# A change to a kernel

A Trainium2 kernel in raw Bass. Each change is traced through the code before it is run; then its result is given, and at the end why.

## The kernel

This version passes the check below. Parts that the changes do not touch are left out, as marked.

~~~python
from contextlib import ExitStack
import numpy as np
import concourse.bass as bass
from concourse import mybir
F32 = mybir.dt.float32
F32R = mybir.dt.float32r
F16 = mybir.dt.float16
BF16 = mybir.dt.bfloat16
I32 = mybir.dt.int32
U32 = mybir.dt.uint32
ALU = mybir.AluOpType
ACT = mybir.ActivationFunctionType
AX = mybir.AxisListType.X
P = 128
EPS = 1e-5
ONE = 1
# ... lines 17 to 20 left out
def attention_phase(nc, sems, x, w_attn, b_attn, w_proj, b_proj, x1_dram, cleared=()):
    B, T, C = x.shape
    H, D = 16, 32
    KC = C // P
    QT = T // P
    G = H // 4
    SCALE = float(D) ** -0.5
    AUX = 3 * D
    VW = 3 * D + 1
# ... lines 30 to 56 left out
    before = []
# ... lines 58 to 62 left out
    with ExitStack() as ctx:
        def sb(name, shape, dt):
            return ctx.enter_context(nc.sbuf_tensor(f"attn_{name}", shape, dt))
        def sem(name):
            return sems.enter_context(nc.semaphore(f"attn_{name}"))
        w_hi = sb("w_hi", [P, KC, 3 * C], F32R)
        w_lo = sb("w_lo", [P, KC, 3 * C], F32R)
# ... lines 70 to 91 left out
        ident = sb("ident", [P, P], F32)
# ... lines 93 to 99 left out
        stats = sb("stats", [P, QT, 6], F32)
        mv = sb("mv", [P, QT, 2], F32)
        veps = sb("veps", [P, QT], F32)
        powm = sb("powm", [P, QT], F32)
        zero = sb("zero", [P, C], F32)
        rstd = sb("rstd", [P, QT], F32)
        psS = ctx.enter_context(nc.psum_tensor("psS", [P, 3, 512], F32))
        psE = ctx.enter_context(nc.psum_tensor("psE", [P, 3, 512], F32))
        psO = ctx.enter_context(nc.psum_tensor("psO", [P, 512], F32))
        psT = ctx.enter_context(nc.psum_tensor("psT", [P, 512], F32))
# ... lines 110 to 139 left out
        stats_done = sem("stats_done")
        mv_done = sem("mv_done")
        veps_done = sem("veps_done")
        rstd_done = sem("rstd_done")
# ... lines 144 to 232 left out
        def _(pe):
            pe.wait_ge(consts_ready, 6)
            pe.wait_ge(zero_ready, 6)
            with pe.Fori(0, B) as b:
# ... lines 237 to 243 left out
                def products(out, lhs, rhs):
                    n = 0
                    for a, c in ((0, 0), (0, 1), (1, 0)):
                        for k in range(KC):
                            last = pe.matmul(out, lhs[a](k), rhs[c](k), start=(n == 0), stop=(n == 3 * KC - 1))
                            n += 1
                    return last
                for s in steps:
# ... lines 252 to 295 left out
                    elif kind == "P2":
# ... lines 297 to 302 left out
                        for j in range(QT):
                            bk, c0 = E_AT[j]
                            width = (QT - j) * P
                            pe.matmul(psE[:, bk, c0:c0 + width], k[0:AUX + 4, i, j * P:(j + 1) * P],
                                      q[0:AUX + 4, i, j * P:T], start=True, stop=True)
                            last = pe.matmul(psE[:, bk, c0:c0 + P], ident_b[:], mask_kq[:],
                                             start=False, stop=True, skip_group_check=True)
                        last.then_inc(e_full, 1)
                    elif kind == "PV":
# ... lines 312 to 317 left out
                        for t in range(QT):
                            for j in range(t + 1):
                                c0 = P_OFF[j] + (t - j) * P
                                for m, part in enumerate((p_hi, p_lo)):
                                    last = pe.matmul(psO[:, t * VW:(t + 1) * VW], part[:, n % 2, c0:c0 + P],
# ... lines 323 to 325 left out
                    elif kind == "Y":
# ... lines 327 to 329 left out
                        for k in range(KC):
                            last = pe.transpose(out[:, k * P:(k + 1) * P], y[:, i, k * P:(k + 1) * P], ident[:])
# ... lines 332 to 339 left out
        def _(act):
# ... lines 341 to 347 left out
            with act.Fori(0, B) as b:
                for s in steps:
# ... lines 350 to 355 left out
                    elif kind in ("Q", "K"):
# ... lines 357 to 359 left out
                        act.activation(ch_hi[:, qk, :], bank[bank_of[n]], ACT.Identity,
                                       bias=bqk[:, qk * G + s[1]:qk * G + s[1] + 1]).then_inc(sh_high, 1)
# ... lines 362 to 390 left out
        def _(dve):
# ... lines 392 to 402 left out
            with dve.Fori(0, B) as b:
                hi_n = 0
                for s in steps:
# ... lines 406 to 426 left out
                    elif kind == "P1":
# ... lines 428 to 432 left out
                        for t in range(QT):
                            bk, c0 = S_AT[t]
                            last = dve.tensor_reduce(rowmax[:, g % 2, t, i:i + 1], psS[:, bk, c0:c0 + (t + 1) * P], AX, ALU.max)
# ... lines 436 to 440 left out
                    elif kind == "PV":
# ... lines 442 to 449 left out
                        dve.tensor_tensor(y[:, :, m * D:(m + 1) * D], ysum[:],
                                          rsum[:, m % 2, :].unsqueeze(2).broadcast_to([P, QT, D]), ALU.mult).then_inc(y_done, 1)
                    elif kind == "Y":
                        dve.tensor_tensor(yT_lo[s[1] % 2], bank[bank_of[n]].rearrange("p (k t) -> p k t", k=KC),
                                          yT_hi[s[1] % 2].bitcast(F32), ALU.subtract).then_inc(sh_free, 1)
                    elif kind == "PR":
# ... lines 456 to 460 left out
                        dve.tensor_tensor(z[:, i, :], bank[bank_of[n]], x_res[:, i % 2, :], ALU.add).then_inc(sh_free, 1)
                        dve.wait_ge(sh_free, ONE + b * NSH + n + 1)
                        dve.bn_stats(stats[:, i, :], z[:, i, :]).then_inc(stats_done, 1)
                dve.wait_ge(stats_done, ONE + (b + 1) * QT)
                dve.memset(veps[:], EPS).then_inc(veps_done, 1)
                for i in range(QT):
                    dve.bn_aggr(mv[:, i, :], stats[:, i, :]).then_inc(mv_done, 1)
                dve.wait_ge(mv_done, (b + 1) * QT)
                dve.wait_ge(veps_done, b * 2 + 1)
                dve.tensor_tensor(veps[:], veps[:], mv[:, :, 1], ALU.add).then_inc(veps_done, 1)
                dve.wait_ge(rstd_done, b + 1)
                for i in range(QT):
                    dve.tensor_scalar(z[:, i, :], z[:, i, :], mv[:, i, 0:1], rstd[:, i:i + 1],
                                      ALU.subtract, ALU.mult).then_inc(x1_done, 1)
# ... lines 475 to 485 stand in the diff
    N, C = x_dram.shape
    NT = N // P
    KC = C // P
    chosen = ctx_w is not None
    if chosen:
        E, F, TOP = ctx_w.shape[0], ctx_w.shape[1], 1
    else:
        E, F, TOP = experts[0].shape[0], experts[0].shape[2], 2
    FC = -(-F // P)
    rows = [min(P, F - f * P) for f in range(FC)]
# ... lines 496 to 501 stand in the diff
        FS = shared[0].shape[1]
        CH = FS // P
        RW = E + 1
    with ExitStack() as outer:
        def sb(name, shape, dt, ctx=outer):
            return ctx.enter_context(nc.sbuf_tensor(f"{tag}_{name}", shape, dt))
        def sem(name):
            return sems.enter_context(nc.semaphore(f"{tag}_{name}"))
        acc = sb("acc", [P, NT, C], F32)
        pos = [sb(f"pos{k}", [P, NT], U32) for k in range(TOP)]
        coef = [sb(f"coef{k}", [P, NT], F32) for k in range(TOP)]
        ident = sb("ident", [P, P], F32)
# ... lines 514 to 521 stand in the diff
            iota_s = sb("iota_s", [1, NS + AHEAD], F32, ctx)
            below = sb("below", [P, P], BF16, ctx)
            ones = sb("ones", [P, P], BF16, ctx)
            sel = [sb(f"sel{k}", [P, NT, E], F32, ctx) for k in range(TOP)]
            sel_b = sb("sel_b", [P, NT, E], BF16, ctx)
            pre = sb("pre", [P, NT + 1, E], F32, ctx)
            posf = sb("posf", [P, NT, E], F32, ctx)
            picked = sb("picked", [P, NT, E], F32, ctx)
# ... lines 530 to 535 left out
            past = sb("past", [1, NS + AHEAD, E - 1], F32, ctx)
            tabf = sb("tabf", [1, 3, NS + AHEAD], F32, ctx)
            if chosen:
                tid = sb("tid", [P, NT], I32, ctx)
                above = sb("above", [P, E + 1, NT], F32, ctx)
                craw = sb("craw", [P, 2, KC, C], F32, ctx)
            else:
# ... lines 543 to 553 left out
                before = sb("before", [P, E, E], F32, ctx)
# ... lines 555 to 560 left out
                silu = sb("silu", [P, 512], F32, ctx)
                h_f = sb("h_f", [P, 512], F32, ctx)
                h_hi = sb("h_hi", [P, 2, 512], F32R, ctx)
                h_lo = sb("h_lo", [P, 2, 512], F32R, ctx)
            psT = ctx.enter_context(nc.psum_tensor(f"{tag}_psT", [P, 2, 512], F32))
            psR = ctx.enter_context(nc.psum_tensor(f"{tag}_psR", [P, 512], F32))
            psG = ctx.enter_context(nc.psum_tensor(f"{tag}_psG", [P, 512], F32))
            psU = ctx.enter_context(nc.psum_tensor(f"{tag}_psU", [P, 512], F32))
            psY = ctx.enter_context(nc.psum_tensor(f"{tag}_psY", [P, 2, 512], F32))
# ... lines 570 to 575 left out
            t_high = sem("t_high")
            t_free = sem("t_free")
# ... lines 578 to 583 left out
            if not chosen:
# ... lines 585 to 593 left out
                up_full = sem("up_full")
# ... lines 595 to 598 left out
                y_full = sem("y_full")
                y_added = sem("y_added")
            block = ctx.enter_context(nc.Block())
            def chunks(eng, body):
# ... lines 603 to 607 left out
            def _(sp):
# ... lines 609 to 620 left out
                else:
# ... lines 622 to 629 left out
                    def body(t, c):
                        n = (2 * t + c + 1) % CH
                        sp.wait_ge(sl_done, ONE + 2 * t + c)
                        load(n, (c + 1) % 2)
# ... lines 634 to 636 left out
            def _(pool):
# ... lines 638 to 652 left out
                if not chosen:
# ... lines 654 to 657 left out
                pool.wait_ge(pos_done, TOP)
                for q in range(NB):
                    pool.wait_ge(x_in[q], 16)
                for t in range(NT):
                    for k in range(TOP):
                        pool.indirect_dma_start(out=sorted_x, out_offset=bass.IndirectOffsetOnAxis(ap=pos[k][:, t:t + 1], axis=0),
                                                in_=acc[:, t, :], in_offset=None).then_inc(scattered[t // BT], 16)
                for q in range(NB):
                    pool.wait_ge(scattered[q], 16 * BT * TOP)
            @block.tensor
            def _(pe):
                def counts(pe):
                    pe.wait_ge(sel_done, 1)
                    s = sel_b[:].rearrange("p t e -> p (t e)")
                    pe.matmul(psR[:, 0:NT * E], below[:], s, start=True, stop=True)
                    pe.matmul(psR[:, 256:256 + NT * E], ones[:], s, start=True, stop=True).then_inc(count_full, 1)
                pe.wait_ge(const_done, 5)
# ... lines 675 to 686 stand in the diff
                else:
                    for t in range(NT):
                        if t % BT == 0:
                            pe.wait_ge(x_in[t // BT], 16)
                        if t >= 2:
                            pe.wait_ge(t_free, t - 1)
                        for k in range(KC):
                            last = pe.transpose(psT[:, t % 2, k * P:(k + 1) * P], acc[:, t, k * P:(k + 1) * P], ident[:])
                        last.then_inc(t_full, 1)
                    pe.wait_ge(wr_done, 2)
                    pe.wait_ge(t_free, NT)
                    for q in range(NB):
                        if q:
                            pe.wait_ge(logit_read, q)
                        products(pe, psG[0:RW, :], [lambda k: wr_hi[:, k, :], lambda k: wr_lo[:, k, :]],
# ... lines 702 to 706 left out
                        for i in range(BT):
                            last = pe.transpose(psR[:, i * RW:(i + 1) * RW], lgT[:, i * P:(i + 1) * P], ident[0:RW, 0:RW])
                        last.then_inc(lg_full, 1)
                    pe.wait_ge(lg_done, NB)
                    gates, ups = [psG, psT[:, 0, :]], [psU, psT[:, 1, :]]
                    def up(t, c, q):
                        slot, g = c % 2, c * NB + q
                        pe.wait_ge(hf_done, ONE + t * 2 * NB + max(g - 1, 0))
                        xs = [lambda k: xT_hi[:, k, q * 512:(q + 1) * 512], lambda k: xT_lo[:, k, q * 512:(q + 1) * 512]]
                        for m, bank in ((0, gates[g % 2]), (1, ups[g % 2])):
                            last = products(pe, bank[:, :], [lambda k: s_hi[:, slot, m, k * P:(k + 1) * P],
                                                             lambda k: s_lo[:, slot, m, k * P:(k + 1) * P]], xs, KC)
                        last.then_inc(up_full, 1)
                    def down(t, c, q):
                        slot, g = c % 2, c * NB + q
                        pe.wait_ge(hl_done, ONE + t * 2 * NB + g + 1)
                        for i in range(BT):
                            m = g * BT + i
                            pe.wait_ge(y_added, ONE + t * 2 * NT + max(m - 1, 0))
                            products(pe, psY[:, m % 2, :], [lambda k: h_hi[:, g % 2, i * P:(i + 1) * P], lambda k: h_lo[:, g % 2, i * P:(i + 1) * P]],
                                     [lambda k: s_hi[:, slot, 2, :], lambda k: s_lo[:, slot, 2, :]], 1).then_inc(y_full, 1)
                    def body(t, c):
                        pe.wait_ge(sl_done, ONE + 2 * t + c + 1)
                        for q in range(NB):
                            up(t, c, q)
                            if q:
                                down(t, c, q - 1)
                            elif c:
                                down(t, c - 1, NB - 1)
                    counts(pe)
                    chunks(pe, body)
                    down((CH - 1) // 2, 0, NB - 1)
            @block.scalar
            def _(act):
                if chosen:
# ... lines 742 to 748 stand in the diff
                    act.copy(xT_hi[:, :, t * P:(t + 1) * P], psT[:, t % 2, :].rearrange("p (k n) -> p k n", k=KC)).then_inc(t_high, 1)
                act.wait_ge(small_in, 32)
                act.copy(wr_hi[:], wr_raw[:]).then_inc(wr_done, 1)
                act.wait_ge(shifted, 1)
                act.activation(ex[:], ex[:], ACT.Exp).then_inc(exp_done, 1)
                act.activation(gate[:], lg[:, :, E], ACT.Exp, scale=-1.0).then_inc(exp_done, 1)
                def high_w(t, c):
                    slot = c % 2
                    act.wait_ge(raw_in[slot], 48 * (t + c // 2 + 1))
                    act.copy(s_hi[:, slot], sraw[:, slot]).then_inc(sh_done, 1)
                def body(t, c):
                    for q in range(NB):
                        g = c * NB + q
                        act.wait_ge(up_full, t * 2 * NB + g + 1)
                        act.wait_ge(hf_done, ONE + t * 2 * NB + g)
                        act.activation(silu[:], gates[g % 2][:, :], ACT.Silu).then_inc(silu_done, 1)
                        act.wait_ge(hf_done, ONE + t * 2 * NB + g + 1)
                        act.wait_ge(y_full, ONE + t * 2 * NT + max(g - 1, 0) * BT)
                        act.copy(h_hi[:, g % 2, :], h_f[:]).then_inc(hh_done, 1)
                        if q == 2:
                            act.wait_ge(y_full, ONE + (2 * t + c) * NT)
                            high_w(t, c + 1)
                gates = [psG, psT[:, 0, :]]
                high_w(0, 0)
                chunks(act, body)
            @block.vector
            def _(dve):
                step = [0]
                def then(ins):
                    step[0] += 1
                    ins.then_inc(route, 1)
                    dve.wait_ge(route, step[0])
                if chosen:
# ... lines 782 to 789 stand in the diff
                    for e in range(1, E):
                        last = dve.tensor_scalar(above[:, e, :], tid[:], float(25000 // E * e), None, ALU.is_ge)
                    then(last)
                    then(dve.tensor_tensor(sel[0][:].rearrange("p t e -> p e t"), above[:, 0:E, :], above[:, 1:E + 1, :], ALU.subtract))
                    dve.tensor_copy(sel_b[:], sel[0][:]).then_inc(sel_done, 1)
                    for n in range(2 * KC):
                        split(n)
                else:
                    for t in range(NT):
                        dve.wait_ge(t_high, t + 1)
                        dst = (slice(None), slice(None), slice(t * P, (t + 1) * P))
                        dve.tensor_tensor(xT_lo[dst], psT[:, t % 2, :].rearrange("p (k n) -> p k n", k=KC), xT_hi[dst].bitcast(F32),
                                          ALU.subtract).then_inc(t_free, 1)
                    dve.wait_ge(wr_done, 1)
                    dve.tensor_tensor(wr_lo[:], wr_raw[:], wr_hi[:].bitcast(F32), ALU.subtract).then_inc(wr_done, 1)
                    for q in range(NB):
# ... lines 806 to 808 left out
                        dve.tensor_copy(lgT[:], psG[0:RW, :]).then_inc(logit_read, 1)
                        dve.wait_ge(lg_full, q + 1)
                        dve.tensor_copy(lg[:, q * BT:(q + 1) * BT, :], psR[:, 0:BT * RW].rearrange("p (t e) -> p t e", t=BT)).then_inc(lg_done, 1)
                    dve.wait_ge(lg_done, NB)
                    full = [P, NT, E]
# ... lines 814 to 844 left out
                full = [P, E, NT]
# ... lines 846 to 851 left out
                full = [P, NT, E]
# ... lines 853 to 859 left out
                full = [1, NS + AHEAD, E - 1]
# ... lines 861 to 882 left out
                def body(t, c):
                    for q in range(NB):
                        g = c * NB + q
                        done = t * 2 * NB + g
                        dve.wait_ge(silu_done, done + 1)
                        dve.wait_ge(hl_done, ONE + done)
                        dve.tensor_tensor(h_f[:], ups[g % 2][:, :], silu[:], ALU.mult).then_inc(hf_done, 1)
                        if q:
                            add(t, c, q - 1)
                        elif c:
                            add(t, c - 1, NB - 1)
                        dve.wait_ge(hh_done, ONE + done + 1)
                        dve.tensor_tensor(h_lo[:, g % 2, :], h_f[:], h_hi[:, g % 2, :].bitcast(F32), ALU.subtract).then_inc(hl_done, 1)
                        if q == 2:
                            low_w(t, c + 1)
                def add(t, c, q):
                    dve.wait_ge(scattered[q], 16 * BT * TOP)
                    for i in range(BT):
                        tok = q * BT + i
                        m = (c * NB + q) * BT + i
                        dve.wait_ge(y_full, ONE + t * 2 * NT + m + 1)
                        dve.scalar_tensor_tensor(acc[:, tok, :], psY[:, m % 2, :], gate[:, tok:tok + 1], acc[:, tok, :],
                                                 ALU.mult, ALU.add).then_inc(y_added, 1)
                low_w(0, 0)
                chunks(dve, body)
                add((CH - 1) // 2, 0, NB - 1)
        with ExitStack() as ctx:
            xs = sb("xs", [P, 2, C], F32, ctx)
            xsT_hi = [sb(f"xsT_hi{s}", [P, KC, P], F32R, ctx) for s in range(2)]
            xsT_lo = [sb(f"xsT_lo{s}", [P, KC, P], F32R, ctx) for s in range(2)]
            silu = sb("silu_s", [P, F], F32, ctx)
            h_f = sb("h_s", [P, 2, F], F32, ctx)
# ... lines 915 to 935 stand in the diff
            init_done = sem("init_done")
# ... lines 937 to 943 stand in the diff
            hhigh_done = sem("hhigh_done")
            hlow_done = sem("hlow_done")
# ... lines 946 to 957 stand in the diff
                wraw_in = sem("wraw_in")
                whigh_done = sem("whigh_done")
# ... lines 960 to 1140 stand in the diff
                def split_w(s):
# ... lines 1142 to 1187 stand in the diff
    def scratch(name, rows):
        return nc.dram_tensor(name, [rows, C], F32, kind="Internal").ap()
    x1, x2 = scratch("x1", B * T), scratch("x2", B * T)
    sx1, sy1 = scratch("sorted_x1", tiles1 * P), scratch("sorted_y1", (tiles1 - 2) * P)
    sx2, sy2 = scratch("sorted_x2", tiles2 * P), scratch("sorted_y2", (tiles2 - 2) * P)
    with ExitStack() as sems:
        attention_phase(nc, sems, x, w_attn, b_attn, w_proj, b_proj, x1.rearrange("(b t) c -> b t c", b=B), (sx1, sx2))
        expert_phase(nc, sems, "chosen", x1, x2, sx1, sy1, tokens=itok.rearrange("b s -> (b s)"), ctx_w=ctx_w)
        expert_phase(nc, sems, "routed", x2, out.rearrange("b s d -> (b s) d"), sx2, sy2,
                     router=(wr, wsg), experts=(wg, wu, wd), shared=(sg, su, sd))
# ... lines 1198 to 1217 left out
~~~

## The check

Each version is built for the chip and then run in the instruction-level simulator with its race detector on. The run must end, and the outputs must be finite and agree with the reference within bounds. A version can fail by a data race, a semaphore race, a deadlock, NaN or inf, wrong values, a read of memory that it has not written, or a refusal by the build. The simulator fills memory that was never written with NaN and refuses most reads of bytes that still belong to an earlier tile. The race detector takes semaphore waits and drains, with what follows from them, as order. Queue order serves between TensorE's matmuls and transposes, except in the row-tile case below; on another engine it does not order a compute instruction's write after an earlier compute instruction's read, whatever the distance. It also counts as data races, when nothing orders them, two engines on one PSUM bank and 32-partition quadrant, reads included; two matmuls from different row tiles of one tiling mode into one bank and quadrant; and two Pool instructions in which different Q7 cores both read or both write the same 16 partitions, the cores being counted from each operand's start partition. A wait on an engine's compute instruction covers its earlier compute instructions. Most reads of SBUF or PSUM bytes last written under another tensor's name are refused, padding included.

## Change 1, to the kernel above

~~~diff
--- before.py
+++ after.py
@@ -475,11 +475,9 @@
 def bcast(ap, shape, at):
     return ap.unsqueeze(at).broadcast_to(shape)
 def products(pe, out, lhs, rhs, chunks):
-    n = 0
-    for a, c in ((0, 0), (0, 1), (1, 0)):
-        for k in range(chunks):
-            last = pe.matmul(out, lhs[a](k), rhs[c](k), start=(n == 0), stop=(n == 3 * chunks - 1))
-            n += 1
+    for k in range(chunks):
+        for n, (a, c) in enumerate(((0, 0), (0, 1), (1, 0))):
+            last = pe.matmul(out, lhs[a](k), rhs[c](k), start=(k == n == 0), stop=(k == chunks - 1 and n == 2))
     return last
 def expert_phase(nc, sems, tag, x_dram, out_dram, sorted_x, sorted_y, tokens=None, ctx_w=None,
                  router=None, experts=None, shared=None):
@@ -496,6 +494,7 @@
     NS = TOP * NT + E - 1
     NS += 1 - NS % 2
     AHEAD = 4
+    GOT = 6
     BT = 4
     NB = NT // BT
     if not chosen:
@@ -514,8 +513,8 @@
         table = sb("table", [1, 4, NS + AHEAD], I32)
         t_expert, t_version, t_changed, t_slot = (table[:, r, :] for r in range(4))
         if chosen:
-            w_hi = sb("w_hi", [P, E, KC, C], F32R)
-            w_lo = sb("w_lo", [P, E, KC, C], F32R)
+            w_hi = [sb(f"w_hi{k}", [P, E, C], F32R) for k in range(KC)]
+            w_lo = [sb(f"w_lo{k}", [P, E, C], F32R) for k in range(KC)]
         with ExitStack() as ctx:
             zeros = sb("zeros", [P, E], F32, ctx)
             iota128 = sb("iota128", [P, NT], F32, ctx)
@@ -675,12 +674,12 @@
                 if chosen:
                     for e in range(E):
                         pe.wait_ge(raw_in[e % 2], 16 * (e // 2 + 1))
-                        for k in range(KC):
-                            n = e * KC + k
+                        for c in range(KC):
+                            n = e * KC + c
                             if n >= 2:
                                 pe.wait_ge(t_free, n - 1)
-                            for c in range(KC):
-                                last = pe.transpose(psT[:, n % 2, c * P:(c + 1) * P], craw[:, e % 2, k, c * P:(c + 1) * P], ident[:])
+                            for k in range(KC):
+                                last = pe.transpose(psT[:, n % 2, k * P:(k + 1) * P], craw[:, e % 2, k, c * P:(c + 1) * P], ident[:])
                             last.then_inc(t_full, 1)
                         if e == 1:
                             counts(pe)
@@ -742,7 +741,7 @@
                     for n in range(E * KC):
                         e, k = n // KC, n % KC
                         act.wait_ge(t_full, n + 1)
-                        act.copy(w_hi[:, e, :, k * P:(k + 1) * P], psT[:, n % 2, :].rearrange("p (c n) -> p c n", c=KC)).then_inc(t_high, 1)
+                        act.copy(w_hi[k][:, e, :], psT[:, n % 2, :]).then_inc(t_high, 1)
                     return
                 for t in range(NT):
                     act.wait_ge(t_full, t + 1)
@@ -782,8 +781,7 @@
                     def split(n):
                         e, k = n // KC, n % KC
                         dve.wait_ge(t_high, n + 1)
-                        dve.tensor_tensor(w_lo[:, e, :, k * P:(k + 1) * P], psT[:, n % 2, :].rearrange("p (c n) -> p c n", c=KC),
-                                          w_hi[:, e, :, k * P:(k + 1) * P].bitcast(F32), ALU.subtract).then_inc(t_free, 1)
+                        dve.tensor_tensor(w_lo[k][:, e, :], psT[:, n % 2, :], w_hi[k][:, e, :].bitcast(F32), ALU.subtract).then_inc(t_free, 1)
                     dve.wait_ge(small_in, 16)
                     dve.memset(above[:, 0, :], 1.0)
                     dve.memset(above[:, E, :], 0.0)
@@ -915,21 +913,22 @@
             hT_hi = [sb(f"hT_hi{s}", [P, FC, P], F32R, ctx) for s in range(2)]
             hT_lo = [sb(f"hT_lo{s}", [P, FC, P], F32R, ctx) for s in range(2)]
             y_sb = sb("y_sb", [P, 2, C], F32, ctx)
-            got = sb("got", [P, 4, C], F32, ctx)
+            got = sb("got", [P, GOT, C], F32, ctx)
             stats = sb("stats", [P, NT, 6], F32, ctx)
             mv = sb("mv", [P, NT, 2], F32, ctx)
             veps = sb("veps", [P, NT], F32, ctx)
             powm = sb("powm", [P, NT], F32, ctx)
             rstd = sb("rstd", [P, NT], F32, ctx)
+            shift = sb("shift", [P, NT], F32, ctx)
             if not chosen:
-                WG, WD = KC * F, FC * C
-                WALL = 2 * WG + WD
-                wraw = sb("wraw", [P, WALL], F32, ctx)
-                wv_hi = sb("wv_hi", [P, 3, WALL], F32R, ctx)
-                wv_lo = sb("wv_lo", [P, 3, WALL], F32R, ctx)
+                widths = [F] * (2 * KC) + [C] * FC
+                starts = [sum(widths[:k]) for k in range(len(widths) + 1)]
+                wraw = sb("wraw", [P, starts[-1]], F32, ctx)
+                wv_hi = [sb(f"wv_hi{k}", [P, 3, w], F32R, ctx) for k, w in enumerate(widths)]
+                wv_lo = [sb(f"wv_lo{k}", [P, 3, w], F32R, ctx) for k, w in enumerate(widths)]
             psX = ctx.enter_context(nc.psum_tensor(f"{tag}_psX", [P, 2, 512], F32))
             psG = ctx.enter_context(nc.psum_tensor(f"{tag}_psG2", [P, 2, 512], F32))
-            psU = ctx.enter_context(nc.psum_tensor(f"{tag}_psU2", [P, 2, 512], F32))
+            psU = psG if chosen else ctx.enter_context(nc.psum_tensor(f"{tag}_psU2", [P, 2, 512], F32))
             psH = ctx.enter_context(nc.psum_tensor(f"{tag}_psH", [P, 512], F32))
             psY = ctx.enter_context(nc.psum_tensor(f"{tag}_psY2", [P, 512], F32))
             xs_in = [sem("xs_in0"), sem("xs_in1")]
@@ -937,7 +936,7 @@
             xT_full = sem("xT_full")
             xhigh_done = sem("xhigh_done")
             xlow_done = sem("xlow_done")
-            up_full = sem("up_full2")
+            gate_full = sem("gate_full")
             silu_done = sem("silu_done2")
             h_done = sem("h_done")
             hT_full = sem("hT_full")
@@ -946,12 +945,13 @@
             y_full = sem("y_full2")
             y_copied = sem("y_copied")
             y_stored = [sem("y_stored0"), sem("y_stored1")]
-            got_in = [sem(f"got_in{r}") for r in range(4)]
+            got_in = [sem(f"got_in{r}") for r in range(GOT)]
             added = sem("added")
             stats_done = sem("stats_done")
             mv_done = sem("mv_done")
             veps_done = sem("veps_done")
             rstd_done = sem("rstd_done")
+            shift_done = sem("shift_done")
             out_done = sem("out_done")
             stored = sem("stored")
             if not chosen:
@@ -960,181 +960,170 @@
                 wlow_done = sem("wlow_done")
             block = ctx.enter_context(nc.Block())
             def tiles(eng, body):
-                body(0, 0, 0)
-                with eng.Fori(0, (NS - 1) // 2) as t:
-                    body(2 * t + 1, t, 1)
-                    body(2 * t + 2, t, 2)
+                body(0, 0)
+                with eng.Fori(1, NS - 1, 2) as i:
+                    body(i, 1)
+                    body(i + 1, 2)
             def entry(eng, row, s, high):
                 return eng.value_load(row[0:1, bass.ds(s, 1)], min_val=0, max_val=high)
-            full = F // P
+            whole = F // P
             @block.sync
             def _(sp):
-                def load_x(s, t, c):
+                def load_x(s, c):
                     sp.dma_start(xs[:, c % 2, :], sorted_x[bass.ds(s * P, P), :]).then_inc(xs_in[c % 2], 16)
-                def load_w(e):
-                    sp.dma_start(wraw[:, 0:WG].rearrange("p (k f) -> p k f", k=KC),
-                                 experts[0][bass.ds(e, 1)].rearrange("a (k p) f -> p (a k) f", p=P)).then_inc(wraw_in, 16)
-                    sp.dma_start(wraw[:, WG:2 * WG].rearrange("p (k f) -> p k f", k=KC),
-                                 experts[1][bass.ds(e, 1)].rearrange("a (k p) f -> p (a k) f", p=P)).then_inc(wraw_in, 16)
-                    down = wraw[:, 2 * WG:WALL].rearrange("p (k c) -> p k c", k=FC)
-                    sp.dma_start(down[:, 0:full, :], experts[2][bass.ds(e, 1), 0:full * P, :]
-                                 .rearrange("a (k p) c -> p (a k) c", p=P)).then_inc(wraw_in, 16)
-                    sp.dma_start(down[0:rows[-1], full, :], experts[2][bass.ds(e, 1), full * P:F, :]
-                                 .rearrange("a p c -> p (a c)")).then_inc(wraw_in, 16)
-                def entries(s):
-                    if chosen:
-                        return None
-                    return entry(sp, t_changed, s, 1), entry(sp, t_version, s, E - 1), entry(sp, t_expert, s, E - 1)
-                def weights(found):
-                    if chosen:
-                        return
-                    changed, version, e = found
+                def load_w(s, changed):
                     with sp.If(changed > 0):
+                        version = entry(sp, t_version, s, E - 1)
+                        e = entry(sp, t_expert, s, E - 1)
                         sp.wait_ge(wlow_done, ONE + version)
-                        load_w(e)
+                        for m in range(2):
+                            sp.dma_start(wraw[:, starts[m * KC]:starts[(m + 1) * KC]].rearrange("p (k f) -> p k f", k=KC),
+                                         experts[m][bass.ds(e, 1)].rearrange("a (k p) f -> p (a k) f", p=P)).then_inc(wraw_in, 16)
+                        down = wraw[:, starts[2 * KC]:].rearrange("p (k c) -> p k c", k=FC)
+                        sp.dma_start(down[:, 0:whole, :], experts[2][bass.ds(e, 1), 0:whole * P, :]
+                                     .rearrange("a (k p) c -> p (a k) c", p=P)).then_inc(wraw_in, 16)
+                        sp.dma_start(down[0:rows[-1], whole, :], experts[2][bass.ds(e, 1), whole * P:F, :]
+                                     .rearrange("a p c -> p (a c)")).then_inc(wraw_in, 16)
                 if not chosen:
                     sp.wait_ge(init_done, 3)
-                load_x(0, 0, 0)
-                weights(entries(0))
-                load_x(1, 0, 1)
-                for s in (1, 2):
-                    weights(entries(s))
-                def body(s, t, c):
-                    found = entries(s + 3)
+                load_x(0, 0)
+                if not chosen:
+                    load_w(0, entry(sp, t_changed, 0, 1))
+                load_x(1, 1)
+                if not chosen:
+                    for s in (1, 2):
+                        load_w(s, entry(sp, t_changed, s, 1))
+                def body(s, c):
+                    if not chosen:
+                        changed = entry(sp, t_changed, s + 3, 1)
                     sp.wait_ge(xT_full, s + 1)
-                    load_x(s + 2, t, c)
+                    load_x(s + 2, c)
                     if c:
-                        sp.wait_ge(y_copied, ONE + s)
+                        sp.wait_ge(y_copied, s)
                         sp.dma_start(sorted_y[bass.ds((s - 1) * P, P), :], y_sb[:, (c - 1) % 2, :]).then_inc(y_stored[(c - 1) % 2], 16)
-                    weights(found)
+                    if not chosen:
+                        load_w(s + 3, changed)
                 tiles(sp, body)
-                sp.wait_ge(y_copied, ONE + NS)
+                sp.wait_ge(y_copied, NS)
                 sp.dma_start(sorted_y[(NS - 1) * P:NS * P, :], y_sb[:, (NS - 1) % 2, :]).then_inc(y_stored[(NS - 1) % 2], 16)
                 sp.wait_ge(xs_in[0], 16 * ((NS + 3) // 2))
                 sp.wait_ge(xs_in[1], 16 * ((NS + 2) // 2))
-                for q in range(NT):
-                    sp.wait_ge(out_done, q + 1)
-                    sp.dma_start(out_dram[q * P:(q + 1) * P, :], acc[:, q, :]).then_inc(stored, 16)
-                sp.wait_ge(stored, 16 * NT)
+                for t in range(0, NT, 2):
+                    sp.wait_ge(out_done, t + 2)
+                    sp.dma_start(out_dram[t * P:(t + 2) * P, :].rearrange("(t p) c -> p t c", p=P), acc[:, t:t + 2, :]).then_inc(stored, 16)
+                sp.wait_ge(stored, 16 * NT // 2)
             @block.gpsimd
             def _(pool):
-                for s in (y_copied, xlow_done, h_done, hlow_done, hT_full, up_full, y_full, *y_stored):
+                for s in y_stored:
                     pool.sem_inc(s, ONE)
                 if not chosen:
                     pool.sem_inc(wlow_done, ONE)
-                if not chosen:
-                    pool.memset(wraw[rows[-1]:P, WALL - C:WALL], 0.0).then_inc(init_done, 1)
+                    pool.memset(wraw[rows[-1]:P, starts[-2]:], 0.0).then_inc(init_done, 1)
+                pool.wait_ge(init_done, 2)
                 pool.wait_ge(y_stored[0], ONE + 16 * ((NS + 1) // 2))
                 pool.wait_ge(y_stored[1], ONE + 16 * (NS // 2))
-                for t in range(NT):
-                    for k in range(TOP):
+                for t in range(NT + BT):
+                    for k in range(TOP if t < NT else 0):
                         n = t * TOP + k
-                        if n >= 4:
-                            pool.wait_ge(added, n - 3)
-                        pool.indirect_dma_start(out=got[:, n % 4, :], out_offset=None, in_=sorted_y,
-                                                in_offset=bass.IndirectOffsetOnAxis(ap=pos[k][:, t:t + 1], axis=0)).then_inc(got_in[n % 4], 16)
-                pool.wait_ge(init_done, 2)
-                pool.wait_ge(veps_done, 1)
-                pool.tensor_tensor(rstd[:], veps[:], powm[:], ALU.pow).then_inc(rstd_done, 1)
+                        if n >= GOT:
+                            pool.wait_ge(added, n - GOT + 1)
+                        pool.indirect_dma_start(out=got[:, n % GOT, :], out_offset=None, in_=sorted_y,
+                                                in_offset=bass.IndirectOffsetOnAxis(ap=pos[k][:, t:t + 1], axis=0)).then_inc(got_in[n % GOT], 16)
+                    if t >= BT and t % BT == BT - 1:
+                        q = t // BT - 1
+                        pool.wait_ge(veps_done, q + 1)
+                        b = slice(q * BT, (q + 1) * BT)
+                        pool.tensor_tensor(rstd[:, b], veps[:, b], powm[:, b], ALU.pow).then_inc(rstd_done, 1)
             @block.tensor
             def _(pe):
                 pe.wait_ge(init_done, 2 if chosen else 3)
-                def turn_x(s, t, c):
-                    pe.wait_ge(xs_in[c % 2], 16 * (t + c // 2 + 1))
-                    pe.wait_ge(xlow_done, ONE + s - 1 if c else ONE)
+                def turn_x(s, c):
+                    pe.wait_ge(xs_in[c % 2], 8 * (s - c % 2) + 16)
                     for k in range(KC):
                         last = pe.transpose(psX[:, c % 2, k * P:(k + 1) * P], xs[:, c % 2, k * P:(k + 1) * P], ident[:])
                     last.then_inc(xT_full, 1)
-                def moving(s):
+                def weights(b, at, n):
+                    high, low = (w_hi, w_lo) if chosen else (wv_hi, wv_lo)
                     if chosen:
-                        e = entry(pe, t_expert, s, E - 1)
-                        both = [lambda k, w=w: w[:, bass.ds(e, 1), k, :].rearrange("p a n -> p (a n)") for w in (w_hi, w_lo)]
-                        return both, both, both
-                    b = entry(pe, t_slot, s, 2)
-                    def part(at, width):
-                        return [lambda k, w=w: w[:, bass.ds(b, 1), at + k * width:at + (k + 1) * width].rearrange("p a n -> p (a n)")
-                                for w in (wv_hi, wv_lo)]
-                    down = [lambda k, w=w: w[0:rows[k], bass.ds(b, 1), 2 * WG + k * C:2 * WG + (k + 1) * C].rearrange("p a n -> p (a n)")
-                            for w in (wv_hi, wv_lo)]
-                    return part(0, F), part(WG, F), down
-                def up(s, t, c):
-                    gate_w, up_w, _ = moving(s)
+                        at = 0
+                    return [lambda k, w=w: w[at + k][0:n[k], bass.ds(b, 1), :].rearrange("p a n -> p (a n)") for w in (high, low)]
+                def where(s):
+                    return entry(pe, t_expert, s, E - 1) if chosen else entry(pe, t_slot, s, 2)
+                def up(s, c, b):
+                    pe.wait_ge(xlow_done, s + 1)
+                    x = [lambda k: xsT_hi[c % 2][:, k, :], lambda k: xsT_lo[c % 2][:, k, :]]
+                    products(pe, psG[:, c % 2, 0:F], x, weights(b, 0, [P] * KC), KC).then_inc(gate_full, 1)
                     if not chosen:
-                        version = entry(pe, t_version, s, E - 1)
-                        pe.wait_ge(wlow_done, ONE + version + 1)
-                    pe.wait_ge(xlow_done, ONE + s + 1)
-                    pe.wait_ge(h_done, ONE + s - 1 if c else ONE)
-                    x = [lambda k: xsT_hi[c % 2][:, k, :], lambda k: xsT_lo[c % 2][:, k, :]]
-                    last = products(pe, psG[:, c % 2, 0:F], x, gate_w, KC)
-                    if not chosen:
-                        last = products(pe, psU[:, c % 2, 0:F], x, up_w, KC)
-                    last.then_inc(up_full, 1)
-                def down(s, t, c):
-                    _, _, down_w = moving(s)
-                    pe.wait_ge(hlow_done, ONE + s + 1)
-                    pe.wait_ge(y_copied, ONE + s)
+                        products(pe, psU[:, c % 2, 0:F], x, weights(b, KC, [P] * KC), KC).then_inc(gate_full, 1)
+                def down(s, c, b):
+                    pe.wait_ge(hlow_done, s + 1)
                     h = [lambda k: hT_hi[c % 2][0:rows[k], k, :], lambda k: hT_lo[c % 2][0:rows[k], k, :]]
-                    products(pe, psY[:, :], h, down_w, FC).then_inc(y_full, 1)
-                def turn_h(s, t, c):
-                    pe.wait_ge(h_done, ONE + s + 1)
-                    pe.wait_ge(hlow_done, ONE + s)
+                    products(pe, psY[:, :], h, weights(b, 2 * KC, rows), FC).then_inc(y_full, 1)
+                def turn_h(s, c):
+                    pe.wait_ge(h_done, s + 1)
                     for k in range(FC):
                         last = pe.transpose(psH[0:rows[k], k * P:(k + 1) * P], h_f[:, c % 2, k * P:k * P + rows[k]], ident[:])
                     last.then_inc(hT_full, 1)
-                def body(s, t, c):
-                    up(s, t, c)
-                    turn_x(s + 1, t, c + 1)
-                    if c:
-                        down(s - 1, t, c - 1)
-                    turn_h(s, t, c)
-                turn_x(0, 0, 0)
-                tiles(pe, body)
-                down(NS - 1, 0, NS - 1)
+                turn_x(0, 0)
+                b = where(0)
+                up(0, 0, b)
+                turn_x(1, 1)
+                turn_h(0, 0)
+                with pe.Fori(1, NS - 1, 2) as i:
+                    b0, b1 = where(i - 1), where(i)
+                    up(i, 1, b1)
+                    turn_x(i + 1, 2)
+                    down(i - 1, 0, b0)
+                    b2 = where(i + 1)
+                    turn_h(i, 1)
+                    up(i + 1, 2, b2)
+                    turn_x(i + 2, 3)
+                    down(i, 1, b1)
+                    turn_h(i + 1, 2)
+                down(NS - 1, 0, where(NS - 1))
             @block.scalar
             def _(act):
-                def high_x(s, t, c):
+                def high_x(s, c):
                     act.wait_ge(xT_full, s + 1)
-                    if c:
-                        act.wait_ge(up_full, ONE + s - 1)
                     act.copy(xsT_hi[c % 2][:], psX[:, c % 2, :].rearrange("p (k n) -> p k n", k=KC)).then_inc(xhigh_done, 1)
                 def split_w(s):
                     if chosen:
                         return
                     changed = entry(act, t_changed, s, 1)
-                    version = entry(act, t_version, s, E - 1)
-                    b = entry(act, t_slot, s, 2)
                     with act.If(changed > 0):
+                        version = entry(act, t_version, s, E - 1)
+                        b = entry(act, t_slot, s, 2)
                         act.wait_ge(wraw_in, version * 64 + 64)
-                        act.copy(wv_hi[:, bass.ds(b, 1), :].rearrange("p a n -> p (a n)"), wraw[:]).then_inc(whigh_done, 1)
-                def copy_y(s, t, c):
-                    act.wait_ge(y_full, ONE + s + 1)
-                    act.wait_ge(y_stored[c % 2], ONE + 16 * t)
+                        for k, w in enumerate(widths):
+                            last = act.copy(wv_hi[k][:, bass.ds(b, 1), :].rearrange("p a n -> p (a n)"), wraw[:, starts[k]:starts[k + 1]])
+                        last.then_inc(whigh_done, 1)
+                def copy_y(s, c, uses):
+                    act.wait_ge(y_full, s + 1)
+                    act.wait_ge(y_stored[c % 2], ONE + uses)
                     act.copy(y_sb[:, c % 2, :], psY[:]).then_inc(y_copied, 1)
-                def body(s, t, c):
-                    act.wait_ge(up_full, ONE + s + 1)
-                    act.wait_ge(h_done, ONE + s)
+                def body(s, c):
+                    act.wait_ge(gate_full, s + 1 if chosen else 2 * s + 1)
                     act.activation(silu[:], psG[:, c % 2, 0:F], ACT.Silu).then_inc(silu_done, 1)
-                    high_x(s + 1, t, c + 1)
+                    high_x(s + 1, c + 1)
                     if c:
-                        copy_y(s - 1, t, c - 1)
-                    act.wait_ge(hT_full, ONE + s + 1)
-                    if c:
-                        act.wait_ge(y_full, ONE + s - 1)
-                    if chosen:
-                        act.copy(hT_hi[c % 2][:], psH[:].rearrange("p (k n) -> p k n", k=FC)).then_inc(hhigh_done, 1)
-                    else:
-                        act.copy(hT_hi[c % 2][:], psH[:, 0:FC * P].rearrange("p (k n) -> p k n", k=FC)).then_inc(hhigh_done, 1)
+                        copy_y(s - 1, c - 1, 8 * (s - c))
+                    act.wait_ge(hT_full, s + 1)
+                    act.copy(hT_hi[c % 2][:], psH[:, 0:FC * P].rearrange("p (k n) -> p k n", k=FC)).then_inc(hhigh_done, 1)
                     split_w(s + 2)
                 split_w(0)
                 split_w(1)
-                high_x(0, 0, 0)
+                high_x(0, 0)
                 tiles(act, body)
-                copy_y(NS - 1, (NS - 1) // 2, 0)
+                copy_y(NS - 1, NS - 1, 8 * (NS - 1))
+                for t in range(NT):
+                    if t % BT == 0:
+                        act.wait_ge(shift_done, t // BT + 1)
+                    act.activation(acc[:, t, :], acc[:, t, :], ACT.Identity, bias=shift[:, t:t + 1], scale=rstd[:, t:t + 1]).then_inc(out_done, 1)
             @block.vector
             def _(dve):
                 dve.memset(psH[:], 0.0).then_inc(init_done, 1)
                 dve.memset(powm[:], -0.5).then_inc(init_done, 1)
-                def low_x(s, t, c):
+                def low_x(s, c):
                     dve.wait_ge(xhigh_done, s + 1)
                     dve.tensor_tensor(xsT_lo[c % 2][:], psX[:, c % 2, :].rearrange("p (k n) -> p k n", k=KC),
                                       xsT_hi[c % 2][:].bitcast(F32), ALU.subtract).then_inc(xlow_done, 1)
@@ -1142,46 +1131,55 @@
                     if chosen:
                         return
                     changed = entry(dve, t_changed, s, 1)
-                    version = entry(dve, t_version, s, E - 1)
-                    b = entry(dve, t_slot, s, 2)
                     with dve.If(changed > 0):
+                        version = entry(dve, t_version, s, E - 1)
+                        b = entry(dve, t_slot, s, 2)
                         dve.wait_ge(whigh_done, version + 1)
-                        dve.tensor_tensor(wv_lo[:, bass.ds(b, 1), :].rearrange("p a n -> p (a n)"), wraw[:],
-                                          wv_hi[:, bass.ds(b, 1), :].rearrange("p a n -> p (a n)").bitcast(F32), ALU.subtract).then_inc(wlow_done, 1)
-                def body(s, t, c):
+                        for k, w in enumerate(widths):
+                            last = dve.tensor_tensor(wv_lo[k][:, bass.ds(b, 1), :].rearrange("p a n -> p (a n)"), wraw[:, starts[k]:starts[k + 1]],
+                                                     wv_hi[k][:, bass.ds(b, 1), :].rearrange("p a n -> p (a n)").bitcast(F32), ALU.subtract)
+                        last.then_inc(wlow_done, 1)
+                def body(s, c):
                     dve.wait_ge(silu_done, s + 1)
-                    dve.wait_ge(hT_full, ONE + s - 1 if c else ONE)
-                    dve.tensor_tensor(h_f[:, c % 2, :], (psG if chosen else psU)[:, c % 2, 0:F], silu[:], ALU.mult).then_inc(h_done, 1)
-                    low_x(s + 1, t, c + 1)
+                    if not chosen:
+                        dve.wait_ge(gate_full, 2 * s + 2)
+                    dve.tensor_tensor(h_f[:, c % 2, :], psU[:, c % 2, 0:F], silu[:], ALU.mult).then_inc(h_done, 1)
+                    low_x(s + 1, c + 1)
                     dve.wait_ge(hhigh_done, s + 1)
                     dve.tensor_tensor(hT_lo[c % 2][:], psH[:, 0:FC * P].rearrange("p (k n) -> p k n", k=FC),
                                       hT_hi[c % 2][:].bitcast(F32), ALU.subtract).then_inc(hlow_done, 1)
                     split_w(s + 2)
                 split_w(0)
                 split_w(1)
-                low_x(0, 0, 0)
+                low_x(0, 0)
                 tiles(dve, body)
-                for t in range(NT):
-                    for k in range(TOP):
-                        n = t * TOP + k
-                        dve.wait_ge(got_in[n % 4], 16 * (n // 4 + 1))
-                        if k:
-                            dve.wait_ge(added, n)
-                        if chosen:
-                            dve.tensor_tensor(acc[:, t, :], acc[:, t, :], got[:, n % 4, :], ALU.add).then_inc(added, 1)
-                        else:
-                            dve.scalar_tensor_tensor(acc[:, t, :], got[:, n % 4, :], coef[k][:, t:t + 1], acc[:, t, :],
-                                                     ALU.mult, ALU.add).then_inc(added, 1)
-                    dve.wait_ge(added, (t + 1) * TOP)
-                    dve.bn_stats(stats[:, t, :], acc[:, t, :]).then_inc(stats_done, 1)
-                dve.wait_ge(stats_done, NT)
-                for q in range(NT):
-                    dve.bn_aggr(mv[:, q, :], stats[:, q, :]).then_inc(mv_done, 1)
-                dve.wait_ge(mv_done, NT)
-                dve.tensor_scalar(veps[:], mv[:, :, 1], EPS, None, ALU.add).then_inc(veps_done, 1)
-                dve.wait_ge(rstd_done, 1)
-                for q in range(NT):
-                    dve.tensor_scalar(acc[:, q, :], acc[:, q, :], mv[:, q, 0:1], rstd[:, q:q + 1], ALU.subtract, ALU.mult).then_inc(out_done, 1)
+                def find_shift(q):
+                    b = slice(q * BT, (q + 1) * BT)
+                    dve.wait_ge(rstd_done, q + 1)
+                    dve.scalar_tensor_tensor(shift[:, b], mv[:, b, 0], -1.0, rstd[:, b], ALU.mult, ALU.mult).then_inc(shift_done, 1)
+                for q in range(NB):
+                    for t in range(q * BT, (q + 1) * BT):
+                        for k in range(TOP):
+                            n = t * TOP + k
+                            dve.wait_ge(got_in[n % GOT], 16 * (n // GOT + 1))
+                            if k:
+                                dve.wait_ge(added, n)
+                            if chosen:
+                                dve.tensor_tensor(acc[:, t, :], acc[:, t, :], got[:, n % GOT, :], ALU.add).then_inc(added, 1)
+                            else:
+                                dve.scalar_tensor_tensor(acc[:, t, :], got[:, n % GOT, :], coef[k][:, t:t + 1], acc[:, t, :],
+                                                         ALU.mult, ALU.add).then_inc(added, 1)
+                        dve.wait_ge(added, (t + 1) * TOP)
+                        dve.bn_stats(stats[:, t, :], acc[:, t, :]).then_inc(stats_done, 1)
+                    dve.wait_ge(stats_done, (q + 1) * BT)
+                    for t in range(q * BT, (q + 1) * BT):
+                        dve.bn_aggr(mv[:, t, :], stats[:, t, :]).then_inc(mv_done, 1)
+                    dve.wait_ge(mv_done, (q + 1) * BT)
+                    b = slice(q * BT, (q + 1) * BT)
+                    dve.tensor_scalar(veps[:, b], mv[:, b, 1], EPS, None, ALU.add).then_inc(veps_done, 1)
+                    if q:
+                        find_shift(q - 1)
+                find_shift(NB - 1)
 def decoder_kernel(nc, x, itok, ctx_w, w_attn, b_attn, w_proj, b_proj, wr, wg, wu, wd, sg, su, sd, wsg, out):
     B, T, C = x.shape
     tiles1, tiles2 = B * T // P + 3 + 2, 2 * (B * T // P) + 7 + 2
~~~

### Trace

1. The hunks, in the diff's order:
- `products`: chunk loop made outermost; `start`/`stop` flags rewritten.
- `GOT = 6` added.
- Chosen `w_hi`/`w_lo` become lists of KC tensors `[P, E, C]`.
- PE transposes of `craw` into `psT` swap k and c; the ACT and DVE splits follow.
- `got` grows to 6 slots; `shift` is added; `wraw` stays, `wv_hi`/`wv_lo` become per-chunk lists; chosen `psU = psG`.
- `up_full2` becomes `gate_full`; six `got_in`; `shift_done` added.
- `tiles` uses `Fori(1, NS - 1, 2)`; many waits and many of the ONE offsets are removed; PE is unrolled by hand; stores are paired; `pool.wait_ge(init_done, 2)` moves up; Pool does `pow` per block; normalisation moves to ACT.

2. `products`: for chunks=4, start is set only at k=0,n=0 and stop only at k=3,n=2. There are twelve matmuls with the same operand pairs as before. One group per bank, so the sum is right.

3. Weight layout. For chunk c, `psT[:, n % 2, k*P:(k+1)*P]` is the transpose of `craw[:, e%2, k, c*P:...]`. Partitions are input rows c*P+p and columns are outputs k*P+n. ACT writes this to `w_hi[n % KC][:, e, :]`, which is chunk c, all 512 columns. `weights` reads `w[at + k][0:n[k], bass.ds(b,1), :]` with `at = 0` when chosen. This is the same matrix as before. `t_full` counts are unchanged; the `craw` reload lines are left out.

4. Loop arithmetic. NS is odd, so i = 1, 3, ..., NS-2. `8 * (s - c % 2) + 16`: s=1 gives 16, s=2 gives 32, s=3 gives 32, each being the tile's own load count. `copy_y` uses: i=1 gives 0 for tiles 0 and 1; i=3 gives 16; the last gives 8(NS-1), which is (NS-1)/2 stores of slot 0. These agree with the former 16*t.

5. Removed PE waits. Does `turn_x(s+1)` overwrite `psX` still being read by `low_x(s-1)`? `up(s)` just before waits `xlow_done >= s+1`, so no. Does `up(s)` overwrite `psG` in use by tile s-2? `turn_h(s-1)` earlier on PE waited `h_done >= s`, which covers it. `turn_h(s)` over `psH`: `down(s-1)` before it waited `hlow_done >= s`. `down(s)` over `psY`: `hlow_done` s+1 follows `hhigh_done` s+1, and ACT issued `copy_y(s-1)` before that hT copy. All four are ordered.

6. Removed ACT and DVE waits. `silu` overwritten at tile s: `gate_full` for s follows `turn_h(s-1)`, which waited for h(s-1), its reader. `xsT_hi`: `xT_full` s+1 follows `up(s-1)`. `hT_hi`: `hT_full` s+1 follows `down(s-1)`, past `down(s-2)`. `h_f`: `silu_done` follows `up(s)`, past `turn_h(s-2)`. The PSUM skill page says matmuls complete in program order, so these chains hold.

7. Does `up(s)` lack its weight wait? The `wlow_done` wait is gone. On DVE `split_w(s)` runs at the end of body s-2, before `low_x(s)` in body s-1; tiles 0 and 1 are split before `low_x(0)`. `xlow_done >= s+1` therefore covers it. A slot overwrite at `split_w(s+2)` follows `hT_full` s+1, hence `down(s-1)`; the slot table's writer is left out, and three versions suffice if it cycles.

8. `gate_full` gets two increments per routed tile, one per chosen tile; the waits 2s+1, 2s+2 and s+1 match. Routed ACT reads `psG` while PE writes `psU`, another bank. The banks total 2+2+2+1+1 = 8.

9. `wraw_in`: two loads from the m loop and two down loads make 64 per version. The pad memset at `starts[-2]` is the last C columns; SP waits `init_done` 3 before loading.

10. Tail, with BT=4 and for illustration NT=16. Pool reaches t=7 after gathers for tiles 0 to 7, then waits `veps_done` 1. DVE posts it after tiles 0 to 3. DVE then finishes tiles 4 to 7 and `find_shift(0)` waits for `rstd_done` 1, which Pool posts next. At t=19 Pool serves q=3. No cycle. `got` slot reuse waits `added >= n-5`, and `got_in` counts n//6+1 loads. ACT waits `shift_done` q+1, after DVE's adds and `bn_stats`; `rstd` is ordered through DVE. acc*rstd - mean*rstd is right, and ScalarE takes per-partition scale and bias. The paired stores sum to 16*NT/2.

11. The moved wait. In the routed phase `init_done` receives three increments: Pool's `pool.memset(wraw[rows[-1]:P, starts[-2]:], 0.0).then_inc(init_done, 1)`, DVE's `psH` memset and DVE's `powm` memset. PE and SP wait for 3. Pool waits for 2. Formerly this stood after the `y_stored` waits, which follow PE's wait for 3, so every increment was already in. Now it stands directly after Pool's own memset. Which two increments meet it? Either memset plus `psH`, or `psH` plus `powm` while the Pool memset is still running. The GPSIMD skill page says that completion gates only what waits on the semaphore and does not hold back following Pool work, so Pool's issue order does not settle this.

12. Does step 11 damage data? Pool's `pow` reads `powm` only after `veps_done`, posted by DVE far later than its `powm` memset; so no data race follows. What remains is a wait for 2 of 3 increments from two engines in no fixed order. In the chosen phase only DVE's two increments exist and the wait is exact.

13. Space: `got` adds 4 KiB and `shift` little; F is not printed, so the total cannot be formed. Six more semaphores overall are unlikely to exhaust the 256 on the core, of which some are reserved.

14. Weighing: buffers, counts and values all close. The one open place is `pool.wait_ge(init_done, 2)` in the routed phase, which different increments can meet. A semaphore race is forecast. The doubt is whether the detector counts Pool's own earlier increment as ordered before Pool's wait, in which case the version would pass.

Verdict before the run: it fails with a semaphore race (chance of passing: 42 in 100).

### Result

The version failed with a semaphore race.

~~~text
SemaphoreRace: Pool (I-5260) waits for semaphore $225 routed_init_done >= 2, which can be met by DVE (I-6266) (incremented it to 1), DVE (I-6267) (incremented it to 2) and also by DVE (I-6266) (incremented it to 1), Pool (I-5257) (incremented it to 3): on hardware the wait may pass after either.
~~~

## Trying a fix

Step 11 found it: `routed_init_done` gets DVE's two `memset` increments (I-6266, I-6267) and Pool's own (I-5257). Pool's moved wait for 2 (I-5260) can be met by both of DVE's, or by I-6266 with I-5257. Only 3 names one set, as PE and SP already wait.

~~~diff
--- before.py
+++ after.py
@@ -1020,5 +1020,5 @@
                     pool.sem_inc(wlow_done, ONE)
                     pool.memset(wraw[rows[-1]:P, starts[-2]:], 0.0).then_inc(init_done, 1)
-                pool.wait_ge(init_done, 2)
+                pool.wait_ge(init_done, 2 if chosen else 3)
                 pool.wait_ge(y_stored[0], ONE + 16 * ((NS + 1) // 2))
                 pool.wait_ge(y_stored[1], ONE + 16 * (NS // 2))
~~~

In the routed phase the wait now counts all three increments, so only one set meets it; the chosen phase keeps its exact 2. No deadlock arises: Pool's memset is issued before the wait, and DVE posts both of its memsets before any wait in that block. No space or semaphore is added. The remaining risk is a second fault behind the first, in the routed loop or the tail, whose other waits appear to close. Chance of passing: 87 in 100.

The patched version passed the check.

The run confirms that a count of 3 in the routed phase satisfies the check; the patched version was not run on a chip. The patch cures the ambiguous wait and keeps the whole change. It gives up no overlap that the code shows: the `y_stored` waits come next, and those stores already follow PE's and SP's waits for 3. Putting the line back after the `y_stored` waits is another place to mend.

## Why change 1 failed

The rule is the check's: with increments of 1, as here, one set of them must meet a wait, unless an uncounted one is ordered after the wait or after those counted, or earlier waits already cover all of them. Formerly the `y_stored` waits stood first, and their stores depend on PE's `pe.wait_ge(init_done, 2 if chosen else 3)`. By the code a chip would not be harmed (not run): Pool's `pow` reads `powm` only after `veps_done`.

The trace in hindsight. The forecast was right, and step 11 decided it: it counted the increments and named both sets before the run. Step 12's reading that no data race follows fits the code. The doubt in step 14, whether Pool's own earlier increment counts as ordered before its wait, is settled: the message lists it as an alternative. Step 7 rests on the left-out writer of the slot table, and step 13 on a space total that is not printed; the patched version's pass supports both in the simulator.

To carry over. When a semaphore wait moves earlier, count every increment, by engine, that may land before the new place, and check that the waited value is the total, that each increment left out is ordered after the wait or after the counted ones, or that earlier waits already cover all of them, as the `y_stored` waits did.
